# A change to a kernel

A Trainium2 kernel in raw Bass. Each change is traced through the code before it is run; then its result is given, and at the end why.

## The inputs

From the reference program:

~~~python
kernel_name = 'mk_gnn_ffn_d1_gnn_r8_70b83b'
~~~

The reference program's inputs, by name, type and shape:

~~~text
x: float32 [6250, 256]
src: int32 [106250]
dst: int32 [106250]
L0_gnn_W1: float32 [256, 512]
L0_gnn_b1: float32 [512]
L0_gnn_W2: float32 [512, 256]
L0_gnn_b2: float32 [256]
L0_ffn_router_w: float32 [8, 256]
L0_ffn_w1: float32 [8, 682, 256]
L0_ffn_w2: float32 [8, 256, 682]
L0_ffn_w3: float32 [8, 682, 256]
~~~

## The kernel

This version passes the check below. Parts that the changes do not touch are left out, as marked.

~~~python
import concourse.bass as bass
from concourse import mybir
from contextlib import ExitStack
RMAX = bass.bass_isa.ReduceOp.max
P = 128
N, C, H, E = 6250, 256, 682, 8
GH = 512
NT = (N + P - 1) // P
ROWS = NT * P
DUMP = ROWS
ALLR = ROWS + P
EDGES = 106250
GT = 8
EG = (EDGES + P * GT - 1) // (P * GT)
ET = EG * GT
QT = 4
NCOPY = 4
TG = 7
NG = NT // TG
FT = (2 * ROWS + E * (P - 1)) // P
MT = FT + 1
TAB = (E - 1) * ROWS + MT * P
HC = 341
KC = 6
KH = 114
W13 = 2 * 4 * HC
W2C = KC * C
W2B = E * W13
WCOLS = W2B + E * W2C
WCH = WCOLS // EG
SY, SX, SW, SH = 64.0, 64.0, 64.0, 4.0
EPS = 1e-5
assert NT == TG * NG and WCH * EG == WCOLS and EG % 2 == 0 and FT % 2 == 1 and NG == 7
def gnn_moe(nc, x, srcT, dstT, src_rows, gw1t, gb1t, gw2, gb2, rwt, wall, out):
    f32, f16, bf16 = mybir.dt.float32, mybir.dt.float16, mybir.dt.bfloat16
    i32, u32 = mybir.dt.int32, mybir.dt.uint32
    ALU, ACT, AX = mybir.AluOpType, mybir.ActivationFunctionType, mybir.AxisListType
    ds = bass.ds
    Offset = bass.IndirectOffsetOnAxis
    dram = lambda name, shape, dt: nc.dram_tensor(name, shape, dt).ap()
    agg = [dram(f"agg{r}", (ALLR, C), f32) for r in range(NCOPY)]
    yhl = dram("yhl", (ALLR, 2 * C), f16)
    xhat_d = dram("xhat_d", (ALLR, C), f32)
    srow_d = dram("srow_d", (2, ET * P), f16)
    table = dram("table", (TAB, 2), i32)
    tiled = lambda t: t.rearrange("(t p) c -> p t c", p=P)
    x_t, out_t, yhl_t, xhat_t = tiled(x), tiled(out), tiled(yhl), tiled(xhat_d)
    agg_t = [tiled(a) for a in agg]
    with ExitStack() as ctx:
        sb = lambda name, shape, dt: ctx.enter_context(nc.sbuf_tensor(name, shape, dt))
        sem = lambda name: ctx.enter_context(nc.semaphore(name))
        WH = sb("WH", [P, WCOLS], f16)
        WL = sb("WL", [P, WCOLS], f16)
# ... lines 54 to 66 left out
        iota_f = sb("iota_f", [P, P], f32)
        iota_h = sb("iota_h", [P, P], f16)
        pcol_i = sb("pcol_i", [P, 1], i32)
        pcol = sb("pcol", [P, 1], f32)
        ident = sb("ident", [P, P], f32)
        before = sb("before", [P, P], f16)
        ones_h = sb("ones_h", [P, P], f16)
        ones_r = sb("ones_r", [1, P], f32)
        mix = sb("mix", [2, P], f16)
        pow_i = sb("pow_i", [P, 1], i32)
        pow_b = sb("pow_b", [P, 1], bf16)
# ... lines 78 to 95 left out
        ROOM = 11520
        room = sb("room", [P, ROOM], f32)
        cur = [0]
        def take(words, dt, pattern=None, **sizes):
            v = room[:, cur[0]:cur[0] + words]
            cur[0] += words
            assert cur[0] <= ROOM, cur[0]
            if dt != f32:
                v = v.bitcast(dt)
            return v.rearrange(pattern, **sizes) if pattern else v
        ybuf = take(2 * GT * C, f16, "p (s k c) -> p s k c", s=2, k=GT)
        obuf = take(2 * GT * C, f32, "p (s k c) -> p s k c", s=2, k=GT)
        srow = take(GT * P, f16, "p (s n) -> p s n", s=2)
        wstage = take(2 * WCH, f32, "p (s n) -> p s n", s=2)
        eqb = take(QT * P, bf16, "p (q n) -> p q n", q=2)
        oneh = take(GT * P // 2, bf16, "p (k n) -> p k n", k=GT)
        msel = take(QT * P, f16, "p (q n) -> p q n", q=2)
        isdup = take(GT, f32)
        away = take(GT, f32)
        eidx = take(2 * GT, i32, "p (s k) -> p s k", s=2)
        gidx_b = take(1, i32)
        gw_a = room[:, 2 * GT * C:2 * GT * C + 8 * C].rearrange("p (j c) -> p j c", c=C)
        cur[0] = 0
        hsum = take(2 * TG * C, f32, "p (s t c) -> p s t c", s=2, t=TG)
        xres = take(2 * TG * C, f32, "p (s t c) -> p s t c", s=2, t=TG)
        xhat = take(TG * C, f32, "p (t c) -> p t c", t=TG)
        hT = take(2 * C, f32, "p (s k n) -> p s k n", s=2, k=2)
        xT = take(2 * C, f32, "p (s k n) -> p s k n", s=2, k=2)
        cur[0] = 0
        xg = take(2 * C, f32, "p (s c) -> p s c", s=2)
        xTh = take(C // 2, f16, "p (k n) -> p k n", k=2)
        xTl = take(C // 2, f16, "p (k n) -> p k n", k=2)
        sg = take(2 * HC, f32, "p (s n) -> p s n", s=2)
        hb = take(KC * KH, f32)
        hTh = take(KC * P // 2, f16, "p (j n) -> p j n", j=KC)
        hTl = take(KC * P // 2, f16, "p (j n) -> p j n", j=KC)
        yg = take(C, f32)
        slots = take(2 * MT, i32, "p (i w) -> p i w", w=2)
        slotsf = slots.bitcast(f32)
        bst = sb("bst", [P, TG, 6], f32)
        mv = sb("mv", [P, TG, 2], f32)
        rstd = sb("rstd", [P, TG], f32)
        mx = sb("mx", [P, TG, 8], f32)
        mxi = sb("mxi", [P, TG, 8], u32)
        sel = sb("sel", [P, 2, TG], f32)
        dif = sb("dif", [P, TG, 8], f32)
        exs = sb("exs", [P, TG, 8], f32)
        prb = sb("prb", [P, 4, TG], f32)
        oneh_e = sb("oneh_e", [P, 2, TG, E], f32)
        picked = sb("picked", [P, TG, E], f16)
        rank = sb("rank", [P, TG, E], f32)
        prod = sb("prod", [P, 2, TG, E], f32)
# ... lines 148 to 157 left out
        jump = sb("jump", [P, E], f32)
        tnum_i = sb("tnum_i", [P, MT], i32)
        tnum = sb("tnum", [P, MT], f32)
        past = sb("past", [P, MT], f32)
        acc_e = sb("acc_e", [P, MT], f32)
        acc_r = sb("acc_r", [P, MT], f32)
        meta = sb("meta", [P, 3, MT], i32)
        gidx = sb("gidx", [P, 2], i32)
        sidx = sb("sidx", [P, 1], i32)
        ps = ctx.enter_context(nc.psum_tensor("ps", [P, 8, 512], f32))
# ... lines 168 to 222 left out
        s_meta = sem("s_meta")
        s_slot = [sem(f"s_slot{s}") for s in range(2)]
        s_cp = sem("s_cp")
        s_xg = [sem(f"s_xg{s}") for s in range(2)]
        p_x = sem("p_x")
        a_x = sem("a_x")
        d_x = sem("d_x")
        p_h = sem("p_h")
        a_s = sem("a_s")
        d_h = sem("d_h")
# ... lines 233 to 239 left out
        ZW = 2560
        INIT_ALL = 16 * ((NCOPY - 1) * (ALLR // P * C // ZW) + 3 + 1 + 1 + 1 + 2 * NG)
        def part(v, i, n=1):
            return v[:, i:i + n] if isinstance(i, int) else v[:, ds(i, n)]
        def apart(eng):
            eng.nop(nofuse=True)
        def later(value):
            return not isinstance(value, int) or value > 0
        def turns(eng, body, count):
            body(0)
            with eng.Fori(1, count) as turn:
                body(turn)
        class Chain:
            def __init__(self, eng, s):
                self.eng, self.s, self.n, self.turn, self.start, self.steps = eng, s, 0, 0, 0, 0
            def __call__(self, ins):
                ins.then_inc(self.s, 1)
                self.n += 1
                self.eng.wait_ge(self.s, self.turn * self.steps + self.n)
                if self.steps:
                    apart(self.eng)
            def enter(self, turn, steps):
                if not self.steps:
                    self.start = self.n
                self.turn, self.steps, self.n = turn, steps, self.start
            def leave(self, count):
                assert self.n - self.start == self.steps, self.n - self.start
                self.n, self.turn, self.steps = self.start + count * self.steps, 0, 0
        @block.sync
        def _(sp):
# ... lines 270 to 285 left out
            for t in (agg[0], xhat_d, out):
                sp.dma_start(t[DUMP:ALLR, :], zeros[:, 0:C]).then_inc(s_init, 16)
            sp.dma_start(yhl[DUMP:ALLR, :], zeros[:, 0:C].bitcast(f16)).then_inc(s_init, 16)
            sp.wait_ge(s_tab, 1)
            sp.dma_start(table.rearrange("(p t) w -> p t w", p=P), tab_init).then_inc(s_init, 16)
# ... lines 291 to 300 left out
            def group_loads(g, s):
                win = sp.value_load(part(win_i[0:1, :], g), min_val=0, max_val=N - 1)
                sp.dma_start(srow[0:2, s, :], part(srow_d, g * GT * P, GT * P)).then_inc(s_row[s], 16)
                with sp.If(wide == 0):
                    for k in range(GT):
                        sp.dma_start(ybuf[16 * k:16 * k + 16, s, 0, :],
                                     yhl[ds(win + 16 * k, 16), :]).then_inc(s_win[s], 16)
                sp.dma_start(wstage[:, s, :], wall[g] if isinstance(g, int)
                             else wall[ds(g, 1), :, :].rearrange("a p n -> p (a n)")).then_inc(s_wst[s], 16)
            for g in range(2):
                group_loads(g, g)
# ... lines 312 to 322 left out
            def sum_loads(g, s):
                a, b = (agg_t[0][:, g * TG:(g + 1) * TG], x_t[:, g * TG:(g + 1) * TG]) if isinstance(g, int) \
                    else (agg_t[0][:, ds(g * TG, TG)], x_t[:, ds(g * TG, TG)])
                sp.dma_start(hsum[:, s, :, :], a).then_inc(s_h0[s], 16)
                sp.dma_start(xres[:, s, :, :], b).then_inc(s_xr[s], 16)
            def sum_loads_behind(g, s, turn):
                sp.wait_ge(s_ht, g * TG + TG)
                apart(sp)
                sp.wait_ge(s_xn, g * TG + TG)
                apart(sp)
                sp.wait_ge(s_st[s], turn * 16 + 16)
                apart(sp)
                sum_loads(g + 2, s)
            sum_loads(0, 0)
            sum_loads(1, 1)
            with sp.Fori(0, 2) as it:
                for s in range(2):
                    sum_loads_behind(it * 2 + s, s, it)
            sum_loads_behind(4, 0, 2)
            sp.wait_ge(s_meta, 1)
            sp.wait_ge(s_scat, 16 * 2 * NT)
            for s in range(2):
                sp.wait_ge(s_st[s], 16 * ((NG + 1 - s) // 2))
            sp.wait_ge(s_sth, 16 * NG)
            def slot_loads(it):
                for s in range(2):
                    i = it * 2 + s
                    row = sp.value_load(meta[0:1, 0, ds(i, 1)], min_val=0, max_val=TAB - P)
                    if later(it * 16):
                        sp.wait_ge(s_slot[s], it * 16)
                    apart(sp)
                    sp.dma_start(slots[:, ds(i, 1), :],
                                 table[ds(row, P), :].rearrange("(a p) w -> p a w", p=P)).then_inc(s_slot[s], 16)
            turns(sp, slot_loads, MT // 2)
        @block.gpsimd
        def _(pool):
            chain = Chain(pool, s_pool)
            chain(pool.memset(zeros, 0.0))
            chain(pool.iota(tab_init, pattern=[[1, TAB // P], [0, 2]], base=0, channel_multiplier=TAB // P))
            chain(pool.memset(tab_init[:, :, 1:2], 0))
            pool.sem_inc(s_zero, 1)
            chain(pool.iota(iota_i[:, :], pattern=[[1, P]], base=0, channel_multiplier=0))
            chain(pool.iota(pcol_i[:, :], pattern=[[0, 1]], base=0, channel_multiplier=1))
            chain(pool.iota(tnum_i[:, :], pattern=[[1, MT]], base=0, channel_multiplier=0))
            chain(pool.iota(pow_i[:, :], pattern=[[0, 1]], base=127 + 63, channel_multiplier=-1))
            chain(pool.memset(ident[:, :], 0.0))
            chain(pool.affine_select(out=ident[:, :], in_=ident[:, :], compare_op=ALU.not_equal, fill=1.0,
                                     base=0, pattern=[[-1, P]], channel_multiplier=1))
            chain(pool.memset(ones_h[:, :], 1.0))
            chain(pool.affine_select(out=before[:, :], in_=ones_h[:, :], compare_op=ALU.is_gt, fill=0.0,
                                     base=0, pattern=[[1, P]], channel_multiplier=-1))
            chain(pool.memset(ones_r[:, :], 1.0))
            chain(pool.memset(mix[:, :], 1.0))
            chain(pool.memset(mix[0:1, :], 64.0))
            pool.sem_inc(s_const, 1)
# ... lines 378 to 383 left out
            def edge_groups(it):
                for s in range(2):
                    g = it * 2 + s
                    with pool.If(wide == 1):
                        if later(g * 4):
                            pool.wait_ge(s_ob, g * 4)
                        for k in range(GT):
                            if later((it * GT + k) * 16):
                                pool.wait_ge(s_win[s], (it * GT + k) * 16)
                            pool.tensor_copy(gidx_b, dst_i[:, ds(g * GT + k, 1)]).then_inc(s_wcp, 1)
                            pool.wait_ge(s_wcp, g * GT + k + 1)
                            apart(pool)
# ... lines 396 to 399 left out
                    for k in range(GT):
# ... lines 401 to 406 left out
                        pool.indirect_dma_start(agg[r][:, :], Offset(ap=eidx[:, s, k:k + 1], axis=0),
                                                obuf[:, s, k, :], None, bounds_check=ALLR - 1, oob_is_err=True,
                                                compute_op=ALU.add).then_inc(s_add[r], 16)
                        if k == NCOPY - 1:
# ... lines 411 to 414 left out
            def add_copy(g, s, turn, r):
                if r == 1:
                    pool.wait_ge(s_h0[s], turn * 16 + 16)
                else:
                    pool.wait_ge(s_h3[s], turn * (16 * (NCOPY - 1)) + 16 * (r - 1))
                apart(pool)
                a = agg_t[r][:, g * TG:(g + 1) * TG] if isinstance(g, int) else agg_t[r][:, ds(g * TG, TG)]
                pool.dma_start(hsum[:, s, :, :], a, accum_op=ALU.add).then_inc(s_h3[s], 16)
            def scatter_group(g, adds):
                pool.wait_ge(s_pos, g + 1)
                apart(pool)
                for t in range(TG):
                    for k in range(2):
                        pool.indirect_dma_start(table[:, :], Offset(ap=place_i[:, k, t:t + 1], axis=0),
                                                load_[:, t, k, :], None).then_inc(s_scat, 16)
                    if adds and t in (1, 3, 5):
                        add_copy(*adds, 1 + (t - 1) // 2)
# ... lines 432 to 439 left out
            scatter_group(6, None)
            def fetch(i, s, seen, done, copies):
                pool.wait_ge(s_slot[s], seen)
                if later(done):
                    pool.wait_ge(p_x, done)
                pool.tensor_copy(gidx[:, s:s + 1], slots[:, i, 0:1] if isinstance(i, int)
                                 else slots[:, ds(i, 1), 0]).then_inc(s_cp, 1)
                pool.wait_ge(s_cp, copies)
                apart(pool)
                pool.indirect_dma_start(xg[:, s, :], None, xhat_d[:, :],
                                        Offset(ap=gidx[:, s:s + 1], axis=0)).then_inc(s_xg[s], 16)
            def add_out(i, copies):
                if later(i * 16):
                    pool.wait_ge(s_acc, i * 16)
                pool.tensor_copy(sidx[:, :], slots[:, i, 0:1] if isinstance(i, int)
                                 else slots[:, ds(i, 1), 0]).then_inc(s_cp, 1)
                pool.wait_ge(s_cp, copies)
                pool.wait_ge(d_y, i + 1)
                apart(pool)
                pool.indirect_dma_start(out[:, :], Offset(ap=sidx[:, :], axis=0), yg, None,
                                        bounds_check=ALLR - 1, oob_is_err=True,
                                        compute_op=ALU.add).then_inc(s_acc, 16)
            pool.wait_ge(s_sth, 16 * NG)
            for s in range(2):
                pool.wait_ge(s_st[s], 16 * ((NG + 1 - s) // 2))
            fetch(0, 0, 16, 0, 1)
            fetch(1, 1, 16, 0, 2)
            def tiles(it):
                for o in range(2):
                    i = it * 2 + 1 + o
                    fetch(i + 1, o, (it + 2) * 16 if o else (it + 2) * 16, i, it * 4 + 2 * o + 3)
                    add_out(i - 1, it * 4 + 2 * o + 4)
            turns(pool, tiles, FT // 2)
            add_out(FT - 1, 2 * FT + 1)
            pool.wait_ge(s_acc, 16 * FT)
        @block.tensor
        def _(pe):
            mm = nc.tensor.matmul
            pe.wait_ge(s_gw, 80)
            pe.wait_ge(s_const, 1)
            for k in range(2):
                for j in range(4):
                    mm(ps[:, k, 0:C], gw_a[:, j, k * P:(k + 1) * P], gw_a[:, 4 + j, :], start=j == 0, stop=j == 3)
            for j in range(4):
                mm(ps[0:1, 2, 0:C], b1col[:, j:j + 1], gw_a[:, 4 + j, :], start=j == 0, stop=False)
            mm(ps[0:1, 2, 0:C], ones_r[0:1, 0:1], b2row[:, :], start=False, stop=True).then_inc(s_w12, 1)
            pe.wait_ge(s_w12c, 1)
            pe.wait_ge(s_edges, 1)
            wide = pe.value_load(wide_i[0:1, 0:1], min_val=0, max_val=1)
            def edge_groups(it):
                for s in range(2):
                    g = it * 2 + s
                    pe.wait_ge(s_row[s], it * 16 + 16)
                    if later(g * 2):
                        pe.wait_ge(s_eq, g * 2)
                    for q in range(2):
                        mm(ps[:, q, :], mix[:, :], srow[0:2, s, q * QT * P:(q + 1) * QT * P],
                           start=True, stop=True).then_inc(s_bc, 1)
                    pe.wait_ge(s_one, g + 1)
                    if later(g):
                        pe.wait_ge(s_idx, g)
                    for q in range(2):
                        pe.wait_ge(s_eq, g * 2 + q + 1)
                        for k in range(QT):
                            e = eqb[:, q, k * P:(k + 1) * P]
                            mm(ps[:, 6, q * QT + k:q * QT + k + 1], e, pow_b[:, :], start=True, stop=True)
                        for k in range(QT):
                            e = eqb[:, q, k * P:(k + 1) * P]
                            last = mm(ps[:, 2 + q, k * P:(k + 1) * P], oneh[:, q * QT + k, :], e,
                                      start=True, stop=True)
                        last.then_inc(s_sel, 1)
                    pe.wait_ge(s_win[s], it * (16 * GT) + 16 * GT)
                    for j in range(GT // 2):
# ... lines 513 to 516 left out
                        for k in (2 * j, 2 * j + 1):
                            rows = ybuf[:, s, 0, :] if k == 0 else ybuf[:, s, ds(wide * k, 1), :]
                            m = msel[:, k // QT, (k % QT) * P:(k % QT + 1) * P]
                            for h in range(2):
                                y = rows[:, h * C:(h + 1) * C] if k == 0 else \
                                    rows[:, :, h * C:(h + 1) * C].rearrange("p a c -> p (a c)")
                                last = mm(ps[:, 4 + j % 2, (k % 2) * C:(k % 2 + 1) * C], m, y,
                                          start=h == 0, stop=h == 1)
                        last.then_inc(s_o, 1)
            turns(pe, edge_groups, EG // 2)
            def node_group(g, s, turn):
                pe.wait_ge(s_h3[s], turn * (16 * (NCOPY - 1)) + 16 * (NCOPY - 1))
                if later(g * TG):
                    pe.wait_ge(s_htc, g * TG)
                if later(g * TG):
                    pe.wait_ge(s_x2, g * TG)
                def turn_sum(t):
                    if t >= 2:
                        pe.wait_ge(s_htc, g * TG + t - 1)
                    for k in range(2):
                        last = nc.tensor.transpose(ps[:, t % 2, k * P:(k + 1) * P],
                                                   hsum[:, s, t, k * P:(k + 1) * P], ident[:, :])
                    last.then_inc(s_ht, 1)
                turn_sum(0)
                for t in range(TG):
                    if t + 1 < TG:
                        turn_sum(t + 1)
                    if t >= 2:
                        pe.wait_ge(s_x2, g * TG + t - 1)
                    pe.wait_ge(s_htc, g * TG + t + 1)
                    z = ps[:, 2 + t % 2, 0:C]
                    for k in range(2):
                        mm(z, hT[:, t % 2, k, :], w12[:, k, :], start=k == 0, stop=False)
                    mm(z, ones_r[:, :], b12[:, :], start=False, stop=True).then_inc(s_z, 1)
                def turn_x(t):
                    if t >= 2:
                        pe.wait_ge(s_xtc, g * TG + t - 1)
                    pe.wait_ge(s_xn, g * TG + t + 1)
                    for k in range(2):
                        last = nc.tensor.transpose(ps[:, 4 + t % 2, k * P:(k + 1) * P],
                                                   xhat[:, t, k * P:(k + 1) * P], ident[:, :])
                    last.then_inc(s_xt, 1)
                if later(g * TG):
                    pe.wait_ge(s_xtc, g * TG)
                if later(g):
                    pe.wait_ge(s_mx, g)
                turn_x(0)
                for t in range(TG):
                    if t + 1 < TG:
                        turn_x(t + 1)
                    pe.wait_ge(s_xtc, g * TG + t + 1)
                    for k in range(2):
                        last = mm(ps[:, 6, t * E:(t + 1) * E], xT[:, t % 2, k, :], rw_sb[:, k, :],
                                  start=k == 0, stop=k == 1)
                    last.then_inc(s_lg, 1)
                pe.wait_ge(s_pk, g + 1)
                if later(g):
                    pe.wait_ge(s_pos, g)
                flat = picked[:, :, :].rearrange("p t e -> p (t e)")
                mm(ps[:, 7, 0:TG * E], before[:, :], flat, start=True, stop=False, skip_group_check=True)
                for d in range(1, TG):
                    mm(ps[:, 7, d * E:TG * E], ones_h[:, :], flat[:, 0:(TG - d) * E], start=False,
                       stop=d == TG - 1, skip_group_check=True)
                for t in range(TG):
                    last = mm(ps[:, 7, 64:64 + E], ones_h[:, :], picked[:, t, :], start=t == 0, stop=t == TG - 1)
                last.then_inc(s_rk, 1)
            def node_groups(it):
                for s in range(2):
                    node_group(it * 2 + s, s, it)
            turns(pe, node_groups, 3)
            node_group(6, 0, 3)
            def turn_tile(i, s, seen):
                pe.wait_ge(s_xg[s], seen)
                if later(i):
                    pe.wait_ge(d_x, i)
                for k in range(2):
                    last = nc.tensor.transpose(ps[:, 6, k * P:(k + 1) * P], xg[:, s, k * P:(k + 1) * P], ident[:, :])
                last.then_inc(p_x, 1)
            def hidden(i, halves, col, first):
                for c in halves:
                    if not first:
                        pe.wait_ge(d_h, i * 2 - 1 + c)
                    for k, (xp, wp) in enumerate(((xTh, WH), (xTh, WL), (xTl, WH))):
                        for kk in range(2):
                            for m in range(2):
                                o = kk * 4 * HC + c * 2 * HC + m * HC
                                last = mm(ps[:, 2 * c + m, 0:HC], xp[:, kk, :], wp[:, ds(col + o, HC)],
                                          start=k == 0 and kk == 0, stop=k == 2 and kk == 1)
                    last.then_inc(p_h, 1)
            def turn_h(i):
                pe.wait_ge(d_h, i * 2 + 2)
                if later(i * 2):
                    pe.wait_ge(d_t, i * 2)
                for j in range(KC):
                    last = nc.tensor.transpose(ps[0:KH, 4 + j // 3, (j % 3) * P:(j % 3 + 1) * P],
                                               hb[:, j * KH:(j + 1) * KH], ident[:, :])
                    if j % 3 == 2:
                        last.then_inc(p_t, 1)
            def output(i, col):
                pe.wait_ge(d_t, i * 2 + 2)
                if later(i):
                    pe.wait_ge(d_y, i)
                for j in range(KC):
                    for n, (hp, wp) in enumerate(((hTh, WH), (hTh, WL), (hTl, WH))):
                        last = mm(ps[:, 7, 0:C], hp[0:KH, j, :], wp[0:KH, ds(col + j * C, C)],
                                  start=j == 0 and n == 0, stop=j == KC - 1 and n == 2)
                last.then_inc(p_y, 1)
            def column(row, i):
                v = meta[0:1, row, i:i + 1] if isinstance(i, int) else meta[0:1, row, ds(i, 1)]
                return pe.value_load(v, min_val=0 if row == 1 else W2B,
                                     max_val=(E - 1) * W13 if row == 1 else W2B + (E - 1) * W2C)
            pe.wait_ge(s_meta, 1)
            turn_tile(0, 0, 16)
            pe.wait_ge(d_x, 1)
            hidden(0, (0, 1), column(1, 0), True)
            turn_tile(1, 1, 16)
            def tiles(it):
                for o in range(2):
                    i = it * 2 + 1 + o
                    pe.wait_ge(d_x, i + 1)
                    w13 = column(1, i)
                    hidden(i, (0,), w13, False)
                    turn_h(i - 1)
                    hidden(i, (1,), w13, False)
                    output(i - 1, column(2, i - 1))
                    turn_tile(i + 1, o, it * 16 + 32)
            turns(pe, tiles, FT // 2)
            turn_h(FT - 1)
            output(FT - 1, column(2, FT - 1))
        @block.scalar
        def _(act):
            copy = lambda o, i, scale=1.0: nc.scalar.activation(o, i, ACT.Copy, scale=scale)
            act.wait_ge(s_w12, 1)
            copy(w12[:, :, :], ps[:, 0:2, 0:C])
            copy(b12[:, :], ps[0:1, 2, 0:C]).then_inc(s_w12c, 1)
            def roots(n):
                act.wait_ge(s_var, n)
                nc.scalar.activation(rstd[:, :], mv[:, :, 1], ACT.Sqrt).then_inc(s_sd, 1)
            with act.Fori(0, NG) as g:
                roots(g + 1)
                act.wait_ge(s_yn, g + 1)
                copy(y_all[:, ds(g * TG, TG), 0:C], x_all[:, ds(g * TG, TG), :], SY).then_inc(s_yh, 1)
            act.wait_ge(s_init, INIT_ALL)
            def edge_groups(it):
                for s in range(2):
                    g = it * 2 + s
                    for q in range(2):
                        act.wait_ge(s_sel, g * 2 + q + 1)
                        copy(msel[:, q, :], ps[:, 2 + q, :]).then_inc(s_selc, 1)
                    if later(g):
                        act.wait_ge(s_free, g)
                    for j in range(GT // 2):
                        act.wait_ge(s_o, g * 4 + j + 1)
                        copy(obuf[:, s, 2 * j:2 * j + 2, :], ps[:, 4 + j % 2, :].rearrange("p (k c) -> p k c", k=2),
                             1.0 / SY).then_inc(s_ob, 1)
                    act.wait_ge(s_wst[s], it * 16 + 16)
                    copy(WH[:, ds(g * WCH, WCH)], wstage[:, s, :], SW).then_inc(s_wh, 1)
            turns(act, edge_groups, EG // 2)
            def node_group(g, s):
                for t in range(TG):
                    act.wait_ge(s_ht, g * TG + t + 1)
                    if later(g * TG + (t - 1 if t >= 2 else 0)):
                        act.wait_ge(s_z, g * TG + (t - 1 if t >= 2 else 0))
                    copy(hT[:, t % 2, :, :], ps[:, t % 2, 0:C].rearrange("p (k n) -> p k n", k=2)).then_inc(s_htc, 1)
                act.wait_ge(s_x2, g * TG + TG)
                o = out_t[:, g * TG:(g + 1) * TG] if isinstance(g, int) else out_t[:, ds(g * TG, TG)]
                act.dma_start(o, xres[:, s, :, :]).then_inc(s_st[s], 16)
                roots(g + NG + 1)
                for t in range(TG):
                    act.wait_ge(s_xt, g * TG + t + 1)
                    if later(g * TG + (t - 1 if t >= 2 else 0)):
                        act.wait_ge(s_lg, g * TG + (t - 1 if t >= 2 else 0))
                    copy(xT[:, t % 2, :, :], ps[:, 4 + t % 2, 0:C].rearrange("p (k n) -> p k n", k=2)).then_inc(s_xtc, 1)
                o = xhat_t[:, g * TG:(g + 1) * TG] if isinstance(g, int) else xhat_t[:, ds(g * TG, TG)]
                act.dma_start(o, xhat).then_inc(s_sth, 16)
                act.wait_ge(s_mx, g + 1)
                nc.scalar.activation(exs[:, :, :], dif[:, :, :], ACT.Exp).then_inc(s_ex, 1)
            def node_groups(it):
                for s in range(2):
                    node_group(it * 2 + s, s)
            turns(act, node_groups, 3)
            node_group(6, 0)
            def high_x(i):
                act.wait_ge(p_x, i + 1)
                copy(xTh, ps[:, 6, 0:C].rearrange("p (k n) -> p k n", k=2), SX).then_inc(a_x, 1)
            def high_h(i):
                for c in range(2):
                    act.wait_ge(p_t, i * 2 + c + 1)
                    if c == 0:
                        if later(i):
                            act.wait_ge(p_y, i)
                    copy(hTh[0:KH, 3 * c:3 * c + 3, :],
                         ps[0:KH, 4 + c, 0:3 * P].rearrange("p (j n) -> p j n", j=3)).then_inc(a_t, 1)
            def silu(i, c, first=False):
                act.wait_ge(p_h, i * 2 + c + 1)
                if not first:
                    act.wait_ge(d_h, i * 2 - 1 + c)
                nc.scalar.activation(sg[:, c, :], ps[:, 2 * c, 0:HC], ACT.Silu,
                                     scale=1.0 / (SX * SW)).then_inc(a_s, 1)
            high_x(0)
            silu(0, 0, True)
            silu(0, 1, True)
            high_x(1)
            def tiles(it):
                for o in range(2):
                    i = it * 2 + 1 + o
                    silu(i, 0)
                    high_h(i - 1)
                    silu(i, 1)
                    high_x(i + 1)
            turns(act, tiles, FT // 2)
            high_h(FT - 1)
        @block.vector
        def _(dve):
            v = nc.vector
            chain = Chain(dve, s_dve)
            cp = v.tensor_copy
            dve.wait_ge(s_zero, 1)
            t0 = tab_init[:, :, 0]
            chain(v.tensor_scalar(t0, t0, P - 1, None, ALU.bitwise_and))
            v.tensor_scalar(t0, t0, DUMP, None, ALU.add).then_inc(s_tab, 1)
            dve.wait_ge(s_in, 48)
            chain(v.tensor_scalar(srow_s, srow_i, 6, None, ALU.logical_shift_right))
            chain(cp(srow_h[:, 0, :], srow_s))
            chain(v.tensor_scalar(srow_s, srow_i, 63, None, ALU.bitwise_and))
            cp(srow_h[:, 1, :], srow_s).then_inc(s_srow, 1)
            chain(cp(loc_f[:, :], dst_i[:, :]))
            grouped = loc_f[:, :].rearrange("p (g k) -> p g k", k=GT)
            v.tensor_reduce(ext[:, 0, :], grouped, AX.X, ALU.max)
            chain(v.tensor_reduce(ext[:, 1, :], grouped, AX.X, ALU.min))
# ... lines 747 to 771 left out
            def norms(src, n):
                for t in range(TG):
                    last = v.bn_stats(bst[:, t, :], src(t))
                chain(last)
                for t in range(TG):
                    last = v.bn_aggr(mv[:, t, :], bst[:, t, :])
                chain(last)
                v.tensor_scalar(mv[:, :, 1], mv[:, :, 1], EPS, None, ALU.add).then_inc(s_var, 1)
                dve.wait_ge(s_sd, n)
                chain(v.reciprocal(rstd[:, :], rstd[:, :]))
            def normed(out_, in_, t):
                return v.tensor_scalar(out_, in_, mv[:, t, 0:1], rstd[:, t:t + 1], ALU.subtract, ALU.mult)
            dve.wait_ge(s_x, 16 * NG)
            with dve.Fori(0, NG) as g:
                chain.enter(g, 3)
                tile = lambda t: x_all[:, ds(g * TG + t, 1), :].rearrange("p a c -> p (a c)")
                norms(tile, g + 1)
                for t in range(TG):
                    last = normed(tile(t), tile(t), t)
                last.then_inc(s_yn, 1)
                dve.wait_ge(s_yh, g + 1)
                v.scalar_tensor_tensor(y_all[:, ds(g * TG, TG), C:2 * C], x_all[:, ds(g * TG, TG), :], SY,
                                       y_all[:, ds(g * TG, TG), 0:C], ALU.mult, ALU.subtract).then_inc(s_yl, 1)
                chain.leave(NG)
            dve.wait_ge(s_init, INIT_ALL)
            def edge_groups(it):
                chain.enter(it, 2 * 3)
                for s in range(2):
# ... lines 800 to 802 left out
                    v.tensor_tensor(oneh, iota_h[:, :].unsqueeze(1).broadcast_to([P, GT, P]),
                                    loc_f[:, ds(g * GT, GT)].unsqueeze(2).broadcast_to([P, GT, P]),
                                    ALU.is_equal).then_inc(s_one, 1)
                    for q in range(2):
                        dve.wait_ge(s_bc, g * 2 + q + 1)
                        v.tensor_tensor(eqb[:, q, :].rearrange("p (k n) -> p k n", k=QT),
                                        ps[:, q, :].rearrange("p (k n) -> p k n", k=QT),
                                        src_f[:, ds(g * GT + q * QT, QT)].unsqueeze(2).broadcast_to([P, QT, P]),
                                        ALU.is_equal).then_inc(s_eq, 1)
                    if later(g):
# ... lines 813 to 816 left out
                    v.tensor_scalar(isdup, ps[:, 6, 0:GT], thr[:, 0:1], None, ALU.is_gt)
                    chain(v.tensor_scalar(away, src_f[:, ds(g * GT, GT)], -1.0, dumpcol[:, 0:1], ALU.mult, ALU.add))
                    chain(v.tensor_tensor(away, away, isdup, ALU.mult))
                    chain(v.tensor_tensor(away, away, src_f[:, ds(g * GT, GT)], ALU.add))
                    cp(eidx[:, s, :], away).then_inc(s_idx, 1)
                    dve.wait_ge(s_wh, g + 1)
                    v.scalar_tensor_tensor(WL[:, ds(g * WCH, WCH)], wstage[:, s, :], SW, WH[:, ds(g * WCH, WCH)],
                                           ALU.mult, ALU.subtract).then_inc(s_wl, 1)
            turns(dve, edge_groups, EG // 2)
            chain.leave(EG // 2)
            def over(col):
                return col.unsqueeze(2).broadcast_to([P, TG, E])
            def node_group(g, s, turn):
                dve.wait_ge(s_xr[s], turn * 16 + 16)
                for t in range(TG):
                    dve.wait_ge(s_z, g * TG + t + 1)
                    v.tensor_tensor(xres[:, s, t, :], ps[:, 2 + t % 2, 0:C], xres[:, s, t, :],
                                    ALU.add).then_inc(s_x2, 1)
                dve.wait_ge(s_x2, g * TG + TG)
                norms(lambda t: xres[:, s, t, :], g + NG + 1)
                if later(g * 16):
                    dve.wait_ge(s_sth, g * 16)
                if later(g * TG):
                    dve.wait_ge(s_xt, g * TG)
                for t in range(TG):
                    normed(xhat[:, t, :], xres[:, s, t, :], t).then_inc(s_xn, 1)
                dve.wait_ge(s_lg, g * TG + TG)
                apart(dve)
                logits = lambda t: ps[:, 6, t * E:(t + 1) * E]
                for t in range(TG):
                    last = v.max(mx[:, t, :], logits(t))
                chain(last)
                for t in range(TG):
                    last = v.max_index(mxi[:, t, :], mx[:, t, :], logits(t))
                chain(last)
                v.tensor_tensor(dif[:, :, :], mx[:, :, :], over(mx[:, :, 0]), ALU.subtract).then_inc(s_mx, 1)
                chain(cp(sel[:, :, :], mxi[:, :, 0:2].rearrange("p t k -> p k t")))
                for k in range(2):
                    last = v.tensor_tensor(oneh_e[:, k, :, :], iota_f[:, 0:E].unsqueeze(1).broadcast_to([P, TG, E]),
                                           over(sel[:, k, :]), ALU.is_equal)
                chain(last)
                v.tensor_tensor(picked[:, :, :], oneh_e[:, 0, :, :], oneh_e[:, 1, :, :], ALU.add).then_inc(s_pk, 1)
                dve.wait_ge(s_ex, g + 1)
                chain(v.tensor_reduce(prb[:, 0, :], exs[:, :, :], AX.X, ALU.add))
                chain(v.reciprocal(prb[:, 1, :], prb[:, 0, :]))
                chain(v.tensor_tensor(prb[:, 2, :], exs[:, :, 1], prb[:, 1, :], ALU.mult))
                chain(v.tensor_tensor(prb[:, 1, :], exs[:, :, 0], prb[:, 1, :], ALU.mult))
                chain(v.tensor_tensor(prb[:, 3, :], prb[:, 1, :], prb[:, 2, :], ALU.add))
                chain(v.tensor_scalar(prb[:, 3, :], prb[:, 3, :], 1e-9, None, ALU.add))
                chain(v.reciprocal(prb[:, 0, :], prb[:, 3, :]))
                if later(g * (16 * 2 * TG)):
                    dve.wait_ge(s_scat, g * (16 * 2 * TG))
                for k in range(2):
                    v.tensor_tensor(loadf[:, :, k, 1], prb[:, 1 + k, :], prb[:, 0, :], ALU.mult)
                    last = cp(load_[:, :, k, 0], tok[:, :])
                chain(last)
                chain(v.tensor_scalar(tok[:, :], tok[:, :], float(TG * P), None, ALU.add))
                dve.wait_ge(s_rk, g + 1)
                chain(v.tensor_tensor(rank[:, :, :], ps[:, 7, 0:TG * E].rearrange("p (t e) -> p t e", e=E),
                                      base[:, :].unsqueeze(1).broadcast_to([P, TG, E]), ALU.add))
                v.tensor_tensor(base[:, :], ps[:, 7, 64:64 + E], base[:, :], ALU.add)
                for k in range(2):
                    last = v.tensor_tensor(prod[:, k, :, :], oneh_e[:, k, :, :], rank[:, :, :], ALU.mult)
                chain(last)
                for k in range(2):
                    last = v.tensor_reduce(place[:, k, :], prod[:, k, :, :], AX.X, ALU.add)
                chain(last)
                cp(place_i[:, :, :], place[:, :, :]).then_inc(s_pos, 1)
            CS = 19
            def node_groups(it):
                chain.enter(it, 2 * CS)
                for s in range(2):
                    node_group(it * 2 + s, s, it)
# ... lines 890 to 892 left out
            dve.wait_ge(s_pos, NG)
            chain(v.tensor_scalar(cnt[:, :], iota_f[:, 0:E], -float(ROWS), float(P - 1), ALU.mult, ALU.add))
            chain(v.tensor_tensor(cnt[:, :], cnt[:, :], base[:, :], ALU.add))
            chain(cp(cnt_i[:, :], cnt[:, :]))
            chain(v.tensor_scalar(cnt_i[:, :], cnt_i[:, :], 7, None, ALU.logical_shift_right))
            chain(cp(ntl[:, :], cnt_i[:, :]))
            chain(v.tensor_scalar(jump[:, :], ntl[:, :], -float(P), float(ROWS), ALU.mult, ALU.add))
            chain(cp(tend[:, 0:1], ntl[:, 0:1]))
            for e in range(1, E):
                chain(v.tensor_tensor(tend[:, e:e + 1], tend[:, e - 1:e], ntl[:, e:e + 1], ALU.add))
            chain(v.memset(acc_e[:, :], 0.0))
            chain(v.tensor_scalar(acc_r[:, :], tnum[:, :], float(P), None, ALU.mult))
            for e in range(E - 1):
                chain(v.tensor_scalar(past[:, :], tnum[:, :], tend[:, e:e + 1], None, ALU.is_ge))
                v.tensor_tensor(acc_e[:, :], acc_e[:, :], past[:, :], ALU.add)
                chain(v.scalar_tensor_tensor(acc_r[:, :], past[:, :], jump[:, e:e + 1], acc_r[:, :], ALU.mult, ALU.add))
            cp(meta[:, 0, :], acc_r[:, :])
            v.tensor_scalar(meta[:, 1, :], acc_e[:, :], float(W13), None, ALU.mult)
            chain(v.tensor_scalar(meta[:, 2, :], acc_e[:, :], float(W2C), float(W2B), ALU.mult, ALU.add))
            v.memset(hb[:, H:KC * KH], 0.0).then_inc(s_meta, 1)
            def low_x(i):
                dve.wait_ge(a_x, i + 1)
                v.scalar_tensor_tensor(xTl, ps[:, 6, 0:C].rearrange("p (k n) -> p k n", k=2), SX, xTh,
                                       ALU.mult, ALU.subtract).then_inc(d_x, 1)
            def low_h(i):
                for c in range(2):
                    dve.wait_ge(a_t, i * 2 + c + 1)
                    if c == 0:
                        if later(i):
                            dve.wait_ge(p_y, i)
                    v.tensor_tensor(hTl[0:KH, 3 * c:3 * c + 3, :],
                                    ps[0:KH, 4 + c, 0:3 * P].rearrange("p (j n) -> p j n", j=3),
                                    hTh[0:KH, 3 * c:3 * c + 3, :], ALU.subtract).then_inc(d_t, 1)
            def gated(i, c):
                dve.wait_ge(a_s, i * 2 + c + 1)
                if later(i * 2):
                    dve.wait_ge(p_t, i * 2)
                v.scalar_tensor_tensor(hb[:, c * HC:(c + 1) * HC], ps[:, 2 * c + 1, 0:HC], SH / (SX * SW),
                                       sg[:, c, :], ALU.mult, ALU.mult).then_inc(d_h, 1)
            def weighed(i, s, turn):
                dve.wait_ge(p_y, i + 1)
                if later(i * 16):
                    dve.wait_ge(s_acc, i * 16)
                dve.wait_ge(s_slot[s], turn * 16 + 16)
                gate = slotsf[:, i, 1:2] if isinstance(i, int) else slotsf[:, ds(i, 1), 1]
                v.tensor_scalar(yg, ps[:, 7, 0:C], gate, 1.0 / (SH * SW), ALU.mult, ALU.mult).then_inc(d_y, 1)
            low_x(0)
            gated(0, 0)
            gated(0, 1)
            low_x(1)
            def tiles(it):
                for o in range(2):
                    i = it * 2 + 1 + o
                    low_h(i - 1)
                    gated(i, 0)
                    gated(i, 1)
                    weighed(i - 1, o, it)
                    low_x(i + 1)
            turns(dve, tiles, FT // 2)
            low_h(FT - 1)
            weighed(FT - 1, (FT - 1) % 2, FT // 2)
def kernel(**inputs):
    import numpy as np
    import concourse.bacc as bacc
    from concourse.bass_utils import run_bass_kernel_spmd
    a = {k: np.asarray(v) for k, v in inputs.items()}
    pad = np.pad
    src = pad(a["src"], (0, ET * P - EDGES), constant_values=DUMP)
    dst = pad(a["dst"], (0, ET * P - EDGES), constant_values=N - 1)
    w1, w3 = (a[n].transpose(0, 2, 1).reshape(E, 2, P, 2, 1, HC) for n in ("L0_ffn_w1", "L0_ffn_w3"))
    w13 = np.concatenate([w1, w3], axis=4).reshape(E * 2, P, 4 * HC).transpose(1, 0, 2).reshape(P, -1)
    w2 = pad(a["L0_ffn_w2"].transpose(0, 2, 1), ((0, 0), (0, KC * KH - H), (0, 0))).reshape(E * KC, KH, C)
    w2 = pad(w2, ((0, 0), (0, P - KH), (0, 0))).transpose(1, 0, 2).reshape(P, -1)
    wall = np.concatenate([w13, w2], axis=1).reshape(P, EG, WCH).transpose(1, 0, 2)
    arrays = {
        "x": pad(a["x"], ((0, ALLR - N), (0, 0))),
        "srcT": src.reshape(ET, P).T, "dstT": dst.reshape(ET, P).T, "src_rows": src.reshape(P, ET),
        "gw1t": a["L0_gnn_W1"].T, "gb1t": a["L0_gnn_b1"].reshape(GH // P, P).T,
# ... lines 971 to 973 left out
    arrays = {f"{k}_dram": np.ascontiguousarray(v) for k, v in arrays.items()}
    nc = bacc.Bacc("TRN2", target_bir_lowering=False, num_devices=1)
    args = [nc.dram_tensor(k, v.shape, mybir.dt.from_np(v.dtype), kind="ExternalInput").ap()
            for k, v in arrays.items()]
    out = nc.dram_tensor("out_dram", (ALLR, C), mybir.dt.float32, kind="ExternalOutput").ap()
# ... lines 979 to 982 left out
~~~

## The check

Each version is built for the chip and then run in the instruction-level simulator with its race detector on. The run must end, and the outputs must be finite and agree with the reference within bounds. A version can fail by a data race, a semaphore race, a deadlock, NaN or inf, wrong values, a read of memory that it has not written, or a refusal by the build. The simulator fills memory that was never written with NaN and refuses most reads of bytes that still belong to an earlier tile. The race detector takes semaphore waits and drains, with what follows from them, as order. Queue order serves between TensorE's matmuls and transposes, except in the row-tile case below; on another engine it does not order a compute instruction's write after an earlier compute instruction's read, whatever the distance. It also counts as data races, when nothing orders them, two engines on one PSUM bank and 32-partition quadrant, reads included; two matmuls from different row tiles of one tiling mode into one bank and quadrant; and two Pool instructions in which different Q7 cores both read or both write the same 16 partitions, the cores being counted from each operand's start partition. A wait on an engine's compute instruction covers its earlier compute instructions. Most reads of SBUF or PSUM bytes last written under another tensor's name are refused, padding included.

## Change 1, to the kernel above

~~~diff
--- before.py
+++ after.py
@@ -18,7 +18,7 @@
 TG = 7
 NG = NT // TG
 FT = (2 * ROWS + E * (P - 1)) // P
-MT = FT + 1
+MT = FT + 3
 TAB = (E - 1) * ROWS + MT * P
 HC = 341
 KC = 6
@@ -123,8 +123,8 @@
         xT = take(2 * C, f32, "p (s k n) -> p s k n", s=2, k=2)
         cur[0] = 0
         xg = take(2 * C, f32, "p (s c) -> p s c", s=2)
-        xTh = take(C // 2, f16, "p (k n) -> p k n", k=2)
-        xTl = take(C // 2, f16, "p (k n) -> p k n", k=2)
+        xTh = take(C, f16, "p (s k n) -> p s k n", s=2, k=2)
+        xTl = take(C, f16, "p (s k n) -> p s k n", s=2, k=2)
         sg = take(2 * HC, f32, "p (s n) -> p s n", s=2)
         hb = take(KC * KH, f32)
         hTh = take(KC * P // 2, f16, "p (j n) -> p j n", j=KC)
@@ -354,6 +354,8 @@
                     sp.dma_start(slots[:, ds(i, 1), :],
                                  table[ds(row, P), :].rearrange("(a p) w -> p a w", p=P)).then_inc(s_slot[s], 16)
             turns(sp, slot_loads, MT // 2)
+            for s in range(2):
+                sp.wait_ge(s_slot[s], MT // 2 * 16)
         @block.gpsimd
         def _(pool):
             chain = Chain(pool, s_pool)
@@ -462,16 +464,18 @@
             pool.wait_ge(s_sth, 16 * NG)
             for s in range(2):
                 pool.wait_ge(s_st[s], 16 * ((NG + 1 - s) // 2))
-            fetch(0, 0, 16, 0, 1)
-            fetch(1, 1, 16, 0, 2)
+            for i in range(3):
+                fetch(i, i % 2, i // 2 * 16 + 16, i - 1, i + 1)
             def tiles(it):
                 for o in range(2):
                     i = it * 2 + 1 + o
-                    fetch(i + 1, o, (it + 2) * 16 if o else (it + 2) * 16, i, it * 4 + 2 * o + 3)
-                    add_out(i - 1, it * 4 + 2 * o + 4)
+                    fetch(i + 2, 1 - o, it * 16 + 32 + 16 * o, i + 1, it * 4 + 2 * o + 4)
+                    add_out(i - 1, it * 4 + 2 * o + 5)
             turns(pool, tiles, FT // 2)
-            add_out(FT - 1, 2 * FT + 1)
+            add_out(FT - 1, 2 * FT + 2)
             pool.wait_ge(s_acc, 16 * FT)
+            pool.wait_ge(s_xg[0], 16 * (FT // 2 + 2))
+            pool.wait_ge(s_xg[1], 16 * (FT // 2 + 1))
         @block.tensor
         def _(pe):
             mm = nc.tensor.matmul
@@ -592,7 +596,7 @@
                 for k in range(2):
                     last = nc.tensor.transpose(ps[:, 6, k * P:(k + 1) * P], xg[:, s, k * P:(k + 1) * P], ident[:, :])
                 last.then_inc(p_x, 1)
-            def hidden(i, halves, col, first):
+            def hidden(i, s, halves, col, first):
                 for c in halves:
                     if not first:
                         pe.wait_ge(d_h, i * 2 - 1 + c)
@@ -600,7 +604,7 @@
                         for kk in range(2):
                             for m in range(2):
                                 o = kk * 4 * HC + c * 2 * HC + m * HC
-                                last = mm(ps[:, 2 * c + m, 0:HC], xp[:, kk, :], wp[:, ds(col + o, HC)],
+                                last = mm(ps[:, 2 * c + m, 0:HC], xp[:, s, kk, :], wp[:, ds(col + o, HC)],
                                           start=k == 0 and kk == 0, stop=k == 2 and kk == 1)
                     last.then_inc(p_h, 1)
             def turn_h(i):
@@ -628,18 +632,19 @@
             pe.wait_ge(s_meta, 1)
             turn_tile(0, 0, 16)
             pe.wait_ge(d_x, 1)
-            hidden(0, (0, 1), column(1, 0), True)
+            hidden(0, 0, (0,), column(1, 0), True)
             turn_tile(1, 1, 16)
+            hidden(0, 0, (1,), column(1, 0), True)
             def tiles(it):
                 for o in range(2):
                     i = it * 2 + 1 + o
+                    w13, w2 = column(1, i), column(2, i - 1)
+                    turn_h(i - 1)
                     pe.wait_ge(d_x, i + 1)
-                    w13 = column(1, i)
-                    hidden(i, (0,), w13, False)
-                    turn_h(i - 1)
-                    hidden(i, (1,), w13, False)
-                    output(i - 1, column(2, i - 1))
+                    hidden(i, 1 - o, (0,), w13, False)
                     turn_tile(i + 1, o, it * 16 + 32)
+                    hidden(i, 1 - o, (1,), w13, False)
+                    output(i - 1, w2)
             turns(pe, tiles, FT // 2)
             turn_h(FT - 1)
             output(FT - 1, column(2, FT - 1))
@@ -696,9 +701,11 @@
                     node_group(it * 2 + s, s)
             turns(act, node_groups, 3)
             node_group(6, 0)
-            def high_x(i):
+            def high_x(i, s):
                 act.wait_ge(p_x, i + 1)
-                copy(xTh, ps[:, 6, 0:C].rearrange("p (k n) -> p k n", k=2), SX).then_inc(a_x, 1)
+                if not isinstance(i, int) or i > 1:
+                    act.wait_ge(p_h, i * 2 - 2)
+                copy(xTh[:, s, :, :], ps[:, 6, 0:C].rearrange("p (k n) -> p k n", k=2), SX).then_inc(a_x, 1)
             def high_h(i):
                 for c in range(2):
                     act.wait_ge(p_t, i * 2 + c + 1)
@@ -713,17 +720,17 @@
                     act.wait_ge(d_h, i * 2 - 1 + c)
                 nc.scalar.activation(sg[:, c, :], ps[:, 2 * c, 0:HC], ACT.Silu,
                                      scale=1.0 / (SX * SW)).then_inc(a_s, 1)
-            high_x(0)
+            high_x(0, 0)
             silu(0, 0, True)
+            high_x(1, 1)
             silu(0, 1, True)
-            high_x(1)
             def tiles(it):
                 for o in range(2):
                     i = it * 2 + 1 + o
+                    high_h(i - 1)
                     silu(i, 0)
-                    high_h(i - 1)
+                    high_x(i + 1, o)
                     silu(i, 1)
-                    high_x(i + 1)
             turns(act, tiles, FT // 2)
             high_h(FT - 1)
         @block.vector
@@ -910,9 +917,10 @@
             v.tensor_scalar(meta[:, 1, :], acc_e[:, :], float(W13), None, ALU.mult)
             chain(v.tensor_scalar(meta[:, 2, :], acc_e[:, :], float(W2C), float(W2B), ALU.mult, ALU.add))
             v.memset(hb[:, H:KC * KH], 0.0).then_inc(s_meta, 1)
-            def low_x(i):
+            def low_x(i, s):
                 dve.wait_ge(a_x, i + 1)
-                v.scalar_tensor_tensor(xTl, ps[:, 6, 0:C].rearrange("p (k n) -> p k n", k=2), SX, xTh,
+                v.scalar_tensor_tensor(xTl[:, s, :, :], ps[:, 6, 0:C].rearrange("p (k n) -> p k n", k=2), SX,
+                                       xTh[:, s, :, :],
                                        ALU.mult, ALU.subtract).then_inc(d_x, 1)
             def low_h(i):
                 for c in range(2):
@@ -936,18 +944,18 @@
                 dve.wait_ge(s_slot[s], turn * 16 + 16)
                 gate = slotsf[:, i, 1:2] if isinstance(i, int) else slotsf[:, ds(i, 1), 1]
                 v.tensor_scalar(yg, ps[:, 7, 0:C], gate, 1.0 / (SH * SW), ALU.mult, ALU.mult).then_inc(d_y, 1)
-            low_x(0)
+            low_x(0, 0)
             gated(0, 0)
+            low_x(1, 1)
             gated(0, 1)
-            low_x(1)
             def tiles(it):
                 for o in range(2):
                     i = it * 2 + 1 + o
                     low_h(i - 1)
                     gated(i, 0)
+                    low_x(i + 1, o)
                     gated(i, 1)
                     weighed(i - 1, o, it)
-                    low_x(i + 1)
             turns(dve, tiles, FT // 2)
             low_h(FT - 1)
             weighed(FT - 1, (FT - 1) % 2, FT // 2)
~~~

### Trace

1. Hunks in order.
 - `MT = FT + 3`: FT = 13560//128 = 105, so MT goes from 106 to 108. This touches TAB, `slots`, `tnum`, `past`, `acc_e`, `acc_r` and `meta`.
 - `xTh`, `xTl` gain a slot axis, so later views in `room` shift.
 - SP waits on `s_slot` at its end.
 - Pool fetches three tiles first, then `fetch(i + 2, 1 - o, ...)`; copy counts change, and there are end waits on `s_xg`.
 - `hidden` takes `s`; the PE prologue is split and the PE loop reordered (banks 0-7).
 - `high_x`, `low_x` take a slot; `high_x` gains a wait on `p_h`; the ACT and DVE loops are reordered.

2. Sizes. TAB/P = 7·49 + 108 = 451. The greatest row of tile 107 is 7·6272 + 107·128 = 57600 = TAB − P, which is the `max_val` of the SP load. At most 105 tiles hold tokens, so tiles 105 to 107 lie in the padding of expert 7. They carry DUMP + (row & 127) from `tab_init`, and `xhat_d[DUMP:ALLR]` is zeroed. Their indices are 6272 to 6399, legal for `xhat_d`. The declaration of `tab_init` is left out; the printed iota and DMA both follow TAB. No fault in the printed lines.

3. Layout of `room` in words: xg 0-512, xTh 512-768, xTl 768-1024, sg to 1706, hb to 2390, hTh to 2774, hTl to 3158, yg to 3414, slots to 3630. The sum is far below 11520. Previously the end was 3370, inside `hsum` (0-3584). Now `slots` overlaps the first 46 words of `xres`. Can a slot load overwrite `xres` still in use? Its last readers are the DMA to `out` and DVE's norm reads. SP waits `s_st[0]` ≥ 64 (groups 0, 2, 4, 6) and `s_meta`, which DVE increments after its last `normed`. Closed by those two waits. The other views stay in `hsum`, whose last reads by PE precede `s_z`, hence `s_meta`; ACT's first write waits `p_x`, which PE issues after `s_meta`.

4. Slot loads. `turns(sp, slot_loads, 54)` covers i = 0..107, and each load waits for `it * 16` on its own semaphore, so one is in flight per semaphore. The final wait of 54·16 equals the total. The count is right.

5. Pool fetches. Prologue: fetch(0) done −1, fetch(1) done 0 (both skipped by `later`), fetch(2) slot 0, seen 32, `p_x` ≥ 1, copy 3. Loop it=0, o=0: i=1, fetch(3), slot 1, seen 32, `p_x` ≥ 2, copy 4, then add_out copy 5. o=1: fetch(4), slot 0, seen 48, `p_x` ≥ 3, copy 6, then 7. it=1 starts at 8. Last: it=51, o=1: i=104, fetch(106), slot 0, seen 51·16+48 = 864 = 54·16, copy 210, then 211; the tail copy is 2·105+2 = 212. All agree.

6. Can fetch(i+2) overwrite `xg` or `gidx` early? Slot i+2 shares with i. `p_x` ≥ i+1 means `turn_tile(i)` finished; it had waited on `s_xg` for fetch(i), so that DMA has also finished reading `gidx`. One fetch is in flight per `s_xg`. `turn_tile(i+1, o, it*16+32)` needs fetch number it+2 of slot o: for i+1=2, 32; for 105 (slot 1), 51·16+32 = 848 = 53·16. End waits: slot 0 has fetches 0..106 even, 54 = FT//2+2; slot 1 has 53. Closed.

7. PE prologue. `turn_tile(0)`, `d_x` ≥ 1, hidden(0, c=0) into banks 0, 1, `turn_tile(1)` into bank 6 after `d_x` ≥ 1, hidden(0, c=1) into banks 2, 3. ACT: high_x(0), silu(0,0) on `p_h` ≥ 1, high_x(1) on `p_x` ≥ 2, silu(0,1) on `p_h` ≥ 2. DVE has the matching order. Each waited item comes earlier on its producer, so the prologue runs through.

8. The new slots of `xTh`. high_x(i+1, o) overwrites the slot of i−1. Readers are hidden(i−1), both halves, and low_x(i−1). The wait is `p_h` ≥ 2(i+1)−2 = 2i, which is reached only after hidden(i−1, c=1). For i+1=2 that is 2; `high_x(1)` fills an unused slot and skips it. DVE's read: `p_x` ≥ i+2 follows `turn_tile(i+1)`, which waited `d_x` ≥ i+1, so low_x(i−1) ended. `xTl` is written after `a_x` ≥ i+2, which carries ACT's `p_h` wait. hidden(i, 1−o): i=1 uses slot 1, i=2 slot 0, matching high_x(2, 0). It waits `d_x` ≥ i+1, after both pieces are written. No race.

9. PSUM in the loop. Bank 6: `turn_tile(i+1)` waits `d_x` ≥ i+1; DVE waits on `a_x`, so ACT's read is over too, and the two readers are ordered. Banks 0, 1: hidden(i,0) waits `d_h` ≥ 2i−1, i.e. gated(i−1,0), itself behind silu. Banks 2, 3: `d_h` ≥ 2i. Banks 4, 5: turn_h(i−1) waits `d_t` ≥ 2(i−1), with `d_t` behind `a_t`. Bank 7: `d_y` ≥ i−1. The Trainium skill's PSUM page counts even two readers on one bank and quadrant as a collision; each pair here has a semaphore chain.

10. Other buffers. gated(i, c) writes `hb` after `p_t` ≥ 2i, so turn_h(i−1) is over. `sg[c]` is rewritten after `d_h` ≥ 2i−1+c. `hTh` and `hTl` wait `p_y` ≥ i−1; output(i−1) waits `d_t` ≥ 2i. `yg` waits `s_acc`. The reordering keeps these. The `hb` tail, words 2388-2389, is set under the same view before `s_meta`.

11. Deadlock at a middle trip i. PE turn_h(i−1) needs gated(i−1,1), a result of hidden(i−1,1) in the previous trip. hidden(i,0) needs low_x(i), from DVE trip i−1. `turn_tile(i+1)` needs fetch(i+1), Pool trip i−1, which needs only `turn_tile(i−1)` and add_out(i−3) before it. ACT: high_h(i−1) after turn_h(i−1), silu(i,0) after hidden(i,0), high_x(i+1) after `turn_tile(i+1)`, silu(i,1) after hidden(i,1). DVE: low_h, gated(i,0), low_x(i+1), gated(i,1), weighed(i−1) after output(i−1), which needs low_h(i−1). Pool: fetch(i+2) needs `turn_tile(i)`, then add_out(i−1) needs weighed(i−1), whose `s_acc` ≥ (i−1)·16 comes from add_out(i−2). No cycle.

12. Last trip i=104: `turn_tile(105)`, high_x(105), low_x(105) match. Then turn_h(104) on `d_h` ≥ 210, output(104), weighed(104, 0, 52) on `s_slot[0]` ≥ 848, available, and `s_acc` reaching 1680. Tile 105's split is never multiplied, harmless.

13. Operands. `xp[:, s, kk, :]` is [128,128] f16; ACT and DVE views are [128,2,128] on both sides. Hoisted `w13, w2` are two loaded values, and `meta` is not rewritten after `s_meta`. Legal as far as printed.

14. Nothing found. The riskiest new access is high_x writing the recycled `xTh` slot, closed by `act.wait_ge(p_h, i * 2 - 2)`. What remains is the unseen declaration of `tab_init`. The forecast is a pass.

Verdict before the run: it passes the check (chance of passing: 90 in 100).

### Result

The version passed the check.

## Why change 1 passed

A near version failed with a semaphore race:

~~~text
SemaphoreRace: The program ends on core 0 but no engine of the core is ordered after these semaphore increments. Wait for each on core 0 before the program ends (a plain Pool drain also waits for Pool's own DMAs):
  semaphore $167 s_slot1: SP (I-631) (incremented it to 864)
~~~

From that version to this one:

~~~diff
--- before.py
+++ after.py
@@ -355,4 +355,6 @@
                                  table[ds(row, P), :].rearrange("(a p) w -> p a w", p=P)).then_inc(s_slot[s], 16)
             turns(sp, slot_loads, MT // 2)
+            for s in range(2):
+                sp.wait_ge(s_slot[s], MT // 2 * 16)
         @block.gpsimd
         def _(pool):
~~~

The change raises `MT` from 106 to 108, so `turns(sp, slot_loads, MT // 2)` starts 54 loads per slot semaphore and each ends at 54·16 = 864. On slot 0, Pool's `fetch(106)` waits for 864. On slot 1, nothing in the loops does: the last `fetch`, of tile 105, waits for 51·16 + 32 = 848; SP's own last wait before reloading is 53·16 = 848; DVE's last slot-1 wait is 832. The load of slot 107 is therefore unconsumed. The added `sp.wait_ge(s_slot[s], MT // 2 * 16)` orders SP after it.

The near version lacks only that loop, and its message names exactly `s_slot1` at 864 by SP. The deciding rule is the message's: the increments it lists must each be waited for before the program ends. With `MT` at 106 the protection was `fetch(105)`, which waited for 848 = 53·16, the final value then.

Inside the loops, `act.wait_ge(p_h, i * 2 - 2)` states the order for the recycled `xTh` slot, but by the printed code that order already holds: before `high_x(i + 1, o)` ACT runs `silu(i, 0)`, which waits for `p_h` ≥ 2i + 1, more than the 2i asked here. A version without it was not run.

On a chip. No chip run of this version is shown, and a pass in the simulator leaves that open.

The trace in hindsight. The forecast was right. Steps 8 to 11 close the reuse and ordering risks. Step 4 matches the final wait with the 54·16 total, but does not ask who else reaches 864 on slot 1; the end-of-program rule stays untested, and step 14 names the `xTh` slot and `tab_init` instead. Step 6 counts the `s_xg` end waits correctly.

Step 11 is false in "which needs only `turn_tile(i−1)` and add_out(i−3)": `fetch` also waits on `s_slot` and `s_cp`. No cycle follows, since SP's loads wait only on their own `s_slot` and `s_meta` and earlier finished phases. The pass settles, for the simulator, step 2's doubt over the left-out `tab_init` declaration.

To carry over. When a change prefetches further or pads a loop's trip count, find for each DMA semaphore the last value incremented and the last value any engine waits for; an unconsumed final load that is also the last DMA on its queue, as here, needs its own wait before the program ends, unless it is Pool's own DMA and a plain Pool drain waits for it.
